# Grouped convolution, dense layer and clamped low-rank experts added to the input

A Trainium2 kernel in raw Bass, and a series of changes to it. Each change is traced through the code, then its result is given.

The kernel loads x in tiles, turns it through `xq` and `xe` with block transposes and a DMA exchange, and convolves it on TensorE with Toeplitz blocks into `conv_ps`. The biased result is turned again into `yT_hi` and `yT_lo` and multiplied by the transposed W (into `z_ps`) and by the low-rank A and B factors (into `side`, then `m_ps`). Every operand of these products is split into a high and a low `F32R` part, and `three` sums three products of these parts. Scalar makes high parts and squares, vector makes low parts, bias adds and the final combination, and GpSimd sorts part of W, adds x and takes the roots. Startup buffers share memory with `x_keep`, `yt`, `zb`, `squares` and the PSUM banks, and explicit semaphores alone order the engines.

## The inputs

The reference program's inputs, by name, type and shape:

~~~text
x: float32 [64, 64, 1024]
cond_128: float32 [64, 128]
fside_S_0: float32 [64]
L0_cond_weight: float32 [64, 16, 9]
L0_cond_c_weight: float32 [64, 128]
L0_ffn_W: float32 [1024, 1024]
L0_ffn_b: float32 [1024]
L0_ffn_A: float32 [8, 1024, 16]
L0_ffn_B: float32 [8, 16, 1024]
L0_ffn_p_scores: float32 [8]
~~~

## The kernel

This version passes the check below.

~~~python
from contextlib import ExitStack
import concourse.bass as bass
from concourse import mybir
F32 = mybir.dt.float32
F32R = mybir.dt.float32r
BF16 = mybir.dt.bfloat16
ALU = mybir.AluOpType
ACT = mybir.ActivationFunctionType
AX_X = mybir.AxisListType.X
P = 128
BANK = 512
C_CLAMP = 0.5
EPS = 1e-6
def build(nc, x, cond, bias, conv_w, cond_w, ffn_w, ffn_b, ffn_a, ffn_bm, p_scores, out):
    N, C, L = x.shape
    CO, CI, K = conv_w.shape
    G = C // CI
    OG = CO // G
    PAD = K // 2
    S = P // CI
    J = L // S
    D = cond.shape[1]
    O = ffn_w.shape[0]
    E, _, R = ffn_a.shape
    ER = E * R
    NB = 4
    W2 = NB * C // P
    NT = NB // W2
    STEPS = N // NB
    XP = L + PAD
    JE = J + 2
    OB = O // P
    H = O // BANK
    SLOTS = 2 * S + S - 1
    Q0 = S // 4
    JB = J // 32
    KT = JB * Q0
    assert KT == S and J == P and OG * S == P and ER == P and S == 2 * PAD and H == 2 and G == NB == 4
    x_tiles = x.rearrange("(t w n) c l -> (t w) (n c) l", w=W2, n=NT)
    out_tiles = out.rearrange("(t w n) c l -> (t w) (n c) l", w=W2, n=NT)
    with ExitStack() as ctx:
        def sb(name, shape, dt=F32):
            return ctx.enter_context(nc.sbuf_tensor(name, shape, dt))
        def sem(name):
            return ctx.enter_context(nc.semaphore(name))
        wt_hi, wt_lo = (sb(f"wt_{h}", [P, S, O], F32R) for h in ("hi", "lo"))
        a_hi, a_lo = (sb(f"a_{h}", [P, S, ER], F32R) for h in ("hi", "lo"))
        pb_hi, pb_lo = (sb(f"pb_{h}", [P, O], F32R) for h in ("hi", "lo"))
        toep_hi, toep_lo = (sb(f"toep_{h}", [P, G, 2, P], F32R) for h in ("hi", "lo"))
        row_add = sb("row_add", [P, G, N])
        b_rows = sb("b_rows", [P, O])
        x_in = sb("x_in", [P, W2, XP])
        x_keep = sb("x_keep", [P, 2, W2, L])
        xq = sb("xq", [P, W2 * L])
        xe = sb("xe", [P, W2 * L])
        xs_hi, xs_lo = (sb(f"xs_{h}", [P, NB, G, JE], F32R) for h in ("hi", "lo"))
        y = sb("y", [P, 2, NB, J])
        yt = sb("yt", [P, 2, NB, J])
        yT_hi, yT_lo = (sb(f"yT_{h}", [P, 2, KT, W2 * P], F32R) for h in ("hi", "lo"))
        u_hi, u_lo = (sb(f"u_{h}", [P, W2 * P], F32R) for h in ("hi", "lo"))
        zb = sb("zb", [P, W2, O])
        squares = sb("squares", [P, O // 2])
        ident = sb("ident", [P, P])
        half = sb("half", [P, 2])
        ssq = sb("ssq", [P, W2, 2])
        norms = sb("norms", [P, W2, 2])
        den = sb("den", [P, W2])
        rden = sb("rden", [P, W2])
        gamma = sb("gamma", [P, W2])
        conv_nat = xe[0:CO, 0:CI * K]
        w_pad = sb("w_pad", [CO, SLOTS, CI])
        cond_nat = xe[0:N, CI * K:CI * K + D]
        cond_w_nat = xe[0:CO, CI * K + D:CI * K + 2 * D]
        w_spare = sb("w_spare", [P, BANK])
        condT = sb("condT", [D, N + CO])
        bias_nat = sb("bias_nat", [1, CO])
        p_nat = sb("p_nat", [1, E])
        p_wide = sb("p_wide", [1, ER])
        ones = sb("ones", [1, N])
        p_col = sb("p_col", [P, 1])
        wide = yt[:, :, :, :].rearrange("p b n j -> p b (n j)").rearrange("p b (g q o) -> p b g q o", g=G, q=S)
        cw_wide, bias_wide = wide[:, 0, :, :, :], wide[0:1, 1, :, :, :]
        a_nat = y[:, :, :, :].rearrange("p c n j -> p (c n j)").rearrange("p (e q r) -> p e q r", e=E, q=S)
        b_nat = zb[:, 1, :]
        w_slots = [zb[:, 0, :], zb[:, 1, :], x_keep[:, 0, 0, :], x_keep[:, 0, 1, :],
                   x_keep[:, 1, 0, :], x_keep[:, 1, 1, :], b_rows[:, :]]
        w_sorted = [v.rearrange("p (k x) -> p k x", k=KT // 2)
                    for v in (w_spare[:, :], squares[:, :], yt[:, 0, :, :].rearrange("p n j -> p (n j)"),
                              yt[:, 1, :, :].rearrange("p n j -> p (n j)"))]
        z_ps = ctx.enter_context(nc.psum_tensor("z_ps", [P, H, BANK], F32))
        m_ps = ctx.enter_context(nc.psum_tensor("m_ps", [P, H, BANK], F32))
        conv_ps = [ctx.enter_context(nc.psum_tensor(f"conv_ps{i}", [P, BANK], F32)) for i in range(3)]
        side = ctx.enter_context(nc.psum_tensor("side", [P, BANK], F32))
        toep_ps, a_ps = conv_ps[0:2], [conv_ps[2], side]
        w_banks = [z_ps[:, 0, :], z_ps[:, 1, :], m_ps[:, 0, :], m_ps[:, 1, :]]
        small_loaded, b_rows_loaded = sem("small_loaded"), sem("b_rows_loaded")
        a_loaded, b_loaded = sem("a_loaded"), sem("b_loaded")
        w_loaded = [sem(f"w_loaded{i}") for i in range(OB)]
        ident_zero, ident_ready, w_pad_zero, w_pad_ready = (
            sem(s) for s in ("ident_zero", "ident_ready", "w_pad_zero", "w_pad_ready"))
        consts_set = sem("consts_set")
        cond_turned, cond_copied, widened, toep_placed, rows_summed, rows_copied = (
            sem(s) for s in ("cond_turned", "cond_copied", "widened", "toep_placed", "rows_summed", "rows_copied"))
        toep_hi_ready, toep_ready = sem("toep_hi_ready"), sem("toep_ready")
        pool_sorted, act_sorted = sem("pool_sorted"), sem("act_sorted")
        w_turned, w_hi_ready, w_ready, w_late_ready = (
            sem(s) for s in ("w_turned", "w_hi_ready", "w_ready", "w_late_ready"))
        a_permuted, a_hi_ready, a_ready, pb_scaled, pb_hi_ready, pb_ready = (
            sem(s) for s in ("a_permuted", "a_hi_ready", "a_ready", "pb_scaled", "pb_hi_ready", "pb_ready"))
        conv_done, u_done, z_done, m_done = sem("conv_done"), sem("u_done"), sem("z_done"), sem("m_done")
        x_edge_hi, x_hi_ready, y_hi_ready, u_hi_ready, squared = (
            sem(s) for s in ("x_edge_hi", "x_hi_ready", "y_hi_ready", "u_hi_ready", "squared"))
        x_ended, x_turned, x_back, x_edge_lo, x_cleared = (
            sem(s) for s in ("x_ended", "x_turned", "x_back", "x_edge_lo", "x_cleared"))
        x_kept, x_lo_ready, conv_biased, y_turned, y_lo_ready, u_lo_ready = (
            sem(s) for s in ("x_kept", "x_lo_ready", "conv_biased", "y_turned", "y_lo_ready", "u_lo_ready"))
        z_biased, gamma_steps, out_ready = sem("z_biased"), sem("gamma_steps"), sem("out_ready")
        z_free, m_free = sem("z_free"), sem("m_free")
        x_added, norms_ready = sem("x_added"), sem("norms_ready")
        exchanged = sem("exchanged")
        x_loaded = [sem(f"x_loaded{w}") for w in range(W2)]
        stored = [[sem(f"stored{s}{w}") for w in range(W2)] for s in range(2)]
        block = ctx.enter_context(nc.Block())
        def steps(engine, step):
            with engine.Fori(0, STEPS // 2 - 1) as pair:
                step(pair * 2 + 1, 1, pair + 1)
                step(pair * 2 + 2, 0, pair + 1)
            step(STEPS - 1, 1, STEPS // 2)
        def is_last(t):
            return isinstance(t, int) and t == STEPS - 1
        def lower(v):
            return v[0:P // 2]
        def x_half(g0):
            return xq[:, :].rearrange("p (a jb g0 jf) -> p a g0 jb jf", jb=JB, g0=2, jf=32)[:, :, g0, :, :]
        x_column0 = lower(xq[:, :].rearrange("p (a jb g0 jf) -> p a g0 jb jf", jb=JB, g0=2, jf=32)[:, :, :, 0, 0])
        def xs_parts(v, g0):
            return v[:, :, :, 0:J].rearrange("p n (gp g0) (jb jf) -> p (n gp) g0 jb jf", g0=2, jf=32)[:, :, g0, :, :]
        def xs_last(v):
            return lower(v[:, :, :, J].rearrange("p n (gp g0) -> p (n gp) g0", g0=2))
        def toep_part(c, q0):
            hi, lo = (v[:, :, c, :].rearrange("p g (qq q0 o) -> p g qq q0 o", qq=4, q0=Q0)[:, :, :, q0, :]
                      for v in (toep_hi, toep_lo))
            nat = toep_ps[c][:, :].rearrange("p (q0 qq g o) -> p q0 g qq o", q0=Q0, qq=4, g=G)
            return hi, lo, nat[:, q0, :, :, :]
        POOL_SORTS, ACT_SORTS = (1, 3, 5, 7, 9, 11, 13), (0, 2, 4, 6, 8, 10, 12, 14, 15)
        def sorted_by(k):
            for sorts, signal in ((POOL_SORTS, pool_sorted), (ACT_SORTS, act_sorted)):
                if k in sorts:
                    return signal, sorts.index(k) + 1
        W_LATE = 2 * OB - 4
        def w_bank(k):
            return w_banks[k % 4 if k < W_LATE else 2 + k % 2]
        def bank_left(k):
            return (w_ready if k < W_LATE else w_hi_ready), k + 1
        def w_whole(k):
            w, a = divmod(k - W_LATE, 2)
            return x_keep[:, 1, w, a * BANK:(a + 1) * BANK].rearrange("p (q o) -> p q o", q=4)
        def w_part(v, k):
            ob, h = divmod(k, 2)
            return v[:, 4 * h:4 * h + 4, ob * P:(ob + 1) * P]
        def sort_w(engine, copy, k):
            ob, h = divmod(k, 2)
            engine.wait_ge(w_loaded[ob], 16)
            if k in (2, 3):
                engine.wait_ge(rows_summed, 1)
            if k >= len(w_sorted):
                engine.wait_ge(w_turned, k - len(w_sorted) + 1)
            for a in range(2):
                jb = 2 * h + a
                part = w_slots[ob % len(w_slots)][:, jb * 32 * S:(jb + 1) * 32 * S].rearrange("p (jf q) -> p q jf", q=S)
                dst = w_sorted[k % len(w_sorted)][:, a * Q0:(a + 1) * Q0, :].rearrange(
                    "p k (qq jf) -> p (k qq) jf", qq=4)
                last = copy(dst, part)
            last.then_inc(sorted_by(k)[0], 1)
        def add_x(engine, f, par, w):
            engine.wait_ge(z_biased, 4 * f + 2 * w + 2)
            engine.tensor_tensor(x_keep[:, par, w, :], x_keep[:, par, w, :], zb[:, w, :],
                                 ALU.add).then_inc(x_added, 1)
        @block.sync
        def _(sp):
            def load_x(tile, w):
                sp.dma_start(x_in[:, w, PAD:XP],
                             x_tiles[bass.ds(tile, 1), :, :].rearrange("a p l -> (a p) l")
                             ).then_inc(x_loaded[w], 16)
            def snapped(value):
                return value if isinstance(value, int) else sp.snap(value)
            def load_w(ob):
                sp.dma_start(w_slots[ob % len(w_slots)], ffn_w[ob * P:(ob + 1) * P, :]).then_inc(w_loaded[ob], 16)
            for w in range(W2):
                sp.sem_inc(stored[1][w], 16)
            for w in range(W2):
                load_x(w, w)
            sp.dma_start(conv_nat, conv_w.rearrange("o i k -> o (i k)")).then_inc(small_loaded, 16)
            sp.dma_start(cond_nat, cond).then_inc(small_loaded, 16)
            sp.dma_start(cond_w_nat, cond_w).then_inc(small_loaded, 16)
            sp.dma_start(bias_nat[:, :], bias.rearrange("(a o) -> a o", a=1)).then_inc(small_loaded, 16)
            sp.dma_start(p_nat[:, :], p_scores.rearrange("(a e) -> a e", a=1)).then_inc(small_loaded, 16)
            for ob in range(len(w_slots)):
                load_w(ob)
                if ob == OB // 2 - 1:
                    sp.dma_start(a_nat, ffn_a.rearrange("e (j q) r -> j e q r", q=S)).then_inc(a_loaded, 16)
            def load_next(t, w):
                tile, turned, kept = (snapped(v) for v in (W2 * t + W2 + w, 4 * t + 2 * w + 2, W2 * t + w + 1))
                sp.wait_ge(x_turned, turned)
                sp.wait_ge(x_kept, kept)
                load_x(tile, w)
            def exchange(t):
                first = isinstance(t, int) and t == 0
                turned, free = (snapped(v) for v in (4 * t + 4, t))
                sp.wait_ge(x_turned, turned)
                if not first:
                    sp.wait_ge(x_back, free)
                for a in range(4):
                    for b in range(4):
                        src = xq[32 * a:32 * a + 32, :].rearrange("p (w b x) -> p w b x", w=W2, b=4)
                        dst = xe[32 * b:32 * b + 32, :].rearrange("p (w a x) -> p w a x", w=W2, a=4)
                        sp.dma_start(dst[:, :, a, :], src[:, :, b, :]).then_inc(exchanged, 16)
            sp.wait_ge(cond_turned, 1)
            sp.wait_ge(w_pad_ready, 1)
            exchange(0)
            sp.wait_ge(w_turned, 2)
            load_w(OB - 1)
            for w in range(W2):
                load_next(0, w)
            sp.wait_ge(w_turned, 4)
            sp.dma_start(b_nat, ffn_bm.rearrange("e r o -> (e r) o")).then_inc(b_loaded, 16)
            sp.wait_ge(w_turned, 14)
            sp.dma_start(b_rows[:, :], ffn_b.rearrange("(a o) -> a o", a=1).partition_broadcast(P)
                         ).then_inc(b_rows_loaded, 16)
            def store(f, par, w):
                tile, whole = (snapped(v) for v in (W2 * f + w, W2 * f + w + 1))
                sp.wait_ge(out_ready, whole)
                sp.dma_start(out_tiles[bass.ds(tile, 1), :, :].rearrange("a p l -> (a p) l"),
                             x_keep[:, par, w, :]).then_inc(stored[par][w], 16)
            exchange(1)
            with sp.Fori(0, STEPS // 2 - 1) as pair:
                for par in (1, 0):
                    t = pair * 2 + (2 - par)
                    for w in range(W2):
                        load_next(t, w)
                    exchange(t + 1)
                    for w in range(W2):
                        store(t - 1, 1 - par, w)
            for w in range(W2):
                store(STEPS - 2, 0, w)
            for w in range(W2):
                store(STEPS - 1, 1, w)
            for w in range(W2):
                sp.wait_ge(stored[0][w], 16 * (STEPS // 2))
                sp.wait_ge(stored[1][w], 16 * (STEPS // 2) + 16)
        WARM0, WARM1, WARM2, WARM3 = 26, 16, 8, 20
        @block.tensor
        def _(pe):
            def three(ps, pairs, first=True, last=True):
                for i, (lh, ll, rh, rl) in enumerate(pairs):
                    for k, (a, b) in enumerate(((lh, rh), (lh, rl), (ll, rh))):
                        mm = pe.matmul(ps, a, b, start=(first and i == 0 and k == 0),
                                       stop=(last and i == len(pairs) - 1 and k == 2))
                return mm
            def conv(t, g):
                first = isinstance(t, int) and t == 0
                if g == 0:
                    pe.wait_ge(x_lo_ready, W2 * t + W2)
                if g == 3:
                    pe.wait_ge(conv_biased, 4 * t + 1)
                elif not first:
                    pe.wait_ge(conv_biased, 4 * t - 4 + (4, 2, 3)[g])
                three(conv_ps[g % 3][:, :].rearrange("p (n j) -> p n j", n=NB),
                      [(toep_hi[:, g, c, :], toep_lo[:, g, c, :],
                        xs_hi[:, :, g, c:c + J], xs_lo[:, :, g, c:c + J]) for c in range(2)]
                      ).then_inc(conv_done, 1)
            def u(f, par):
                pe.wait_ge(y_lo_ready, 4 * f + 4)
                three(side[:, 0:W2 * P],
                      [(a_hi[:, q, :], a_lo[:, q, :], yT_hi[:, par, q, :], yT_lo[:, par, q, :])
                       for q in range(KT)]).then_inc(u_done, 1)
            def z(f, par, w, h, part):
                if part == 0:
                    if h == H - 1:
                        pe.wait_ge(w_late_ready, 4)
                    pe.wait_ge(z_free, 4 * f + 2 * w + h + 1)
                rows, cols = slice(w * P, (w + 1) * P), slice(h * BANK, (h + 1) * BANK)
                mm = three(z_ps[:, h, :],
                           [(yT_hi[:, par, q, rows], yT_lo[:, par, q, rows],
                             wt_hi[:, q, cols], wt_lo[:, q, cols]) for q in (2 * part, 2 * part + 1)],
                           first=(part == 0), last=(part == 3))
                if part == 3:
                    mm.then_inc(z_done, 1)
            def m(f, w):
                if w == 0:
                    pe.wait_ge(pb_ready, 1)
                    pe.wait_ge(u_lo_ready, f + 1)
                pe.wait_ge(m_free, W2 * f + w + 1)
                rows = slice(w * P, (w + 1) * P)
                for h in range(H):
                    cols = slice(h * BANK, (h + 1) * BANK)
                    mm = three(m_ps[:, h, :],
                               [(u_hi[:, rows], u_lo[:, rows], pb_hi[:, cols], pb_lo[:, cols])])
                mm.then_inc(m_done, 1)
            def keep_warm(count):
                for _ in range(count):
                    pe.transpose(w_banks[0][:, 0:P], ident[:, :], ident[:, :])
            pe.wait_ge(ident_ready, 1)
            keep_warm(WARM0)
            pe.wait_ge(small_loaded, 16 * 5)
            pe.transpose(side[:, 0:N], cond_nat, ident[0:N, 0:N])
            pe.transpose(side[:, N:N + CO], cond_w_nat, ident[0:CO, 0:CO]).then_inc(cond_turned, 1)
            keep_warm(WARM1)
            pe.wait_ge(cond_copied, 1)
            pe.wait_ge(widened, 3)
            pe.wait_ge(consts_set, 1)
            for g in range(G):
                pe.matmul(side[:, N * g:N * (g + 1)], cw_wide[:, g, :, :].rearrange("d q o -> d (q o)"),
                          condT[:, 0:N], start=True, stop=False)
                pe.matmul(side[:, N * g:N * (g + 1)],
                          bias_wide[:, g, :, :].rearrange("d q o -> d (q o)"), ones[:, :],
                          start=False, stop=True)
            pe.matmul(a_ps[0][:, 0:2], p_wide[:, :], ones[:, 0:2], start=True, stop=True).then_inc(rows_summed, 1)
            def place_toep(c):
                pe.wait_ge(w_pad_ready, 1)
                for q in range(S):
                    first = S * c + S - 1 - q
                    mm = pe.matmul(toep_ps[c][:, q * CO:(q + 1) * CO],
                                   w_pad[:, first:first + S, :].rearrange("o k i -> o (k i)"),
                                   ident[0:CO, 0:CO], start=True, stop=True)
                mm.then_inc(toep_placed, 1)
            def permute_a(part):
                for jb in (2 * part, 2 * part + 1):
                    for q0 in range(Q0):
                        kt = jb * Q0 + q0
                        cols = slice(kt % 4 * ER, (kt % 4 + 1) * ER)
                        for qq in range(4):
                            mm = pe.matmul(a_ps[part][32 * qq:32 * qq + 32, cols], ident[:, 32 * jb:32 * jb + 32],
                                           a_nat[:, :, 4 * q0 + qq, :], start=True, stop=True)
                mm.then_inc(a_permuted, 1)
            def turn_w(k):
                pe.wait_ge(*sorted_by(k))
                if k >= 4:
                    pe.wait_ge(*bank_left(k - 4 if k < W_LATE else k - 2))
                for a in range(4):
                    tr = pe.transpose(w_bank(k)[:, a * P:(a + 1) * P], w_sorted[k % len(w_sorted)][:, a, :],
                                      ident[:, :])
                tr.then_inc(w_turned, 1)
            for k in range(8):
                turn_w(k)
                if k in (1, 3):
                    place_toep(k // 2)
            pe.wait_ge(a_loaded, 16)
            pe.wait_ge(rows_copied, 1)
            for part in range(2):
                permute_a(part)
            for k in range(8, 2 * OB):
                turn_w(k)
            keep_warm(WARM2)
            pe.wait_ge(toep_ready, 2)
            pe.wait_ge(a_ready, 2)
            for g in range(G):
                conv(0, g)
            keep_warm(WARM3)
            pe.wait_ge(w_ready, W_LATE)
            def step(t, par, turn):
                f, fp = t - 1, 1 - par
                u(f, fp)
                for part in range(4):
                    z(f, fp, 0, 0, part)
                for part in range(3):
                    z(f, fp, 0, 1, part)
                conv(t, 0)
                z(f, fp, 0, 1, 3)
                m(f, 0)
                conv(t, 1)
                z(f, fp, 1, 0, 0)
                conv(t, 2)
                z(f, fp, 1, 0, 1)
                conv(t, 3)
                for part in range(2, 4):
                    z(f, fp, 1, 0, part)
                for part in range(4):
                    z(f, fp, 1, 1, part)
                m(f, 1)
            steps(pe, step)
            u(STEPS - 1, 1)
            for w in range(W2):
                for h in range(H):
                    if (w, h) == (W2 - 1, H - 1):
                        m(STEPS - 1, w)
                    for part in range(4):
                        z(STEPS - 1, 1, w, h, part)
                if w < W2 - 1:
                    m(STEPS - 1, w)
        @block.scalar
        def _(act):
            def copy(dst, src):
                return act.activation(dst, src, ACT.Copy)
            def x_edge_high(t):
                act.wait_ge(x_back, t + 1)
                if not (isinstance(t, int) and t == 0):
                    act.wait_ge(conv_done, 4 * t)
                copy(xs_last(xs_hi), x_column0).then_inc(x_edge_hi, 1)
            def x_high(t, g0):
                act.wait_ge(x_cleared, t + 1)
                copy(xs_parts(xs_hi, g0), x_half(g0)).then_inc(x_hi_ready, 1)
            def y_high(t, par, g):
                act.wait_ge(y_turned, 4 * t + g + 1)
                yv = yT_hi[:, par, :, :].rearrange("p k (n g o) -> p g n k o", n=NB, g=G)
                copy(yv[:, g, :, :, :],
                     yt[:, g % 2, :, :].rearrange("p n (k o) -> p n k o", k=KT)).then_inc(y_hi_ready, 1)
            def u_high(f):
                act.wait_ge(u_done, f + 1)
                copy(u_hi[:, :], side[:, 0:W2 * P]).then_inc(u_hi_ready, 1)
            def square_z(f, w, after_m=False):
                if after_m:
                    act.wait_ge(squared, 4 * f + 2 * w + 1)
                act.wait_ge(z_biased, 4 * f + 2 * w + 2)
                act.activation(squares[:, :].bitcast(BF16), zb[:, w, :], ACT.Square,
                               accum_out=ssq[:, w, 0:1]).then_inc(squared, 1)
            def square_m(f, w, after_z=True):
                act.wait_ge(squared, 4 * f + 2 * w + after_z)
                act.wait_ge(m_done, W2 * f + w + 1)
                act.activation(squares[:, :].bitcast(BF16), m_ps[:, :, :].rearrange("p h c -> p (h c)"), ACT.Square,
                               accum_out=ssq[:, w, 1:2]).then_inc(squared, 1)
            def w_high(k):
                act.wait_ge(w_turned, k + 1)
                if k >= W_LATE:
                    copy(w_whole(k), w_bank(k).rearrange("p (q o) -> p q o", q=4))
                copy(w_part(wt_hi, k), w_bank(k).rearrange("p (q o) -> p q o", q=4)).then_inc(w_hi_ready, 1)
            def sort(k):
                sort_w(act, copy, k)
            def a_high(part):
                act.wait_ge(a_permuted, part + 1)
                copy(a_hi[:, 4 * part:4 * part + 4, :],
                     a_ps[part][:, :].rearrange("p (k x) -> p k x", x=ER)).then_inc(a_hi_ready, 1)
            def bias_conv(g):
                act.wait_ge(conv_done, g + 1)
                if g >= 2:
                    act.wait_ge(y_turned, g - 1)
                for n in range(NB):
                    last = act.activation(y[:, g % 2, n, :], conv_ps[g % 3][:, n * J:(n + 1) * J], ACT.Identity,
                                          bias=row_add[:, g, n:n + 1])
                last.then_inc(conv_biased, 1)
            def toep_high(c):
                act.wait_ge(toep_placed, c + 1)
                for q0 in range(Q0):
                    hi, _, nat = toep_part(c, q0)
                    last = copy(hi, nat)
                last.then_inc(toep_hi_ready, 1)
            act.wait_ge(cond_turned, 1)
            copy(condT[:, :], side[0:D, 0:N + CO]).then_inc(cond_copied, 1)
            act.wait_ge(cond_copied, 1)
            copy(cw_wide[:, :, :, :],
                 condT[:, N:N + CO].rearrange("d (g o) -> d g o", g=G).unsqueeze(2)
                 .to_broadcast([D, G, S, OG])).then_inc(widened, 1)
            act.wait_ge(small_loaded, 16 * 5)
            copy(bias_wide[:, :, :, :],
                 bias_nat[:, :].rearrange("a (g o) -> a g o", g=G).unsqueeze(2)
                 .to_broadcast([1, G, S, OG])).then_inc(widened, 1)
            copy(p_wide[:, :].rearrange("a (e r) -> a e r", e=E),
                 p_nat[:, :].unsqueeze(2).to_broadcast([1, E, R])).then_inc(widened, 1)
            act.wait_ge(w_pad_zero, 1)
            copy(w_pad[:, S - 1:S - 1 + K, :],
                 conv_nat.rearrange("o (i k) -> o k i", k=K)).then_inc(w_pad_ready, 1)
            sort(0)
            act.wait_ge(rows_summed, 1)
            copy(row_add[:, :, :], side[:, 0:G * N].rearrange("p (g n) -> p g n", g=G))
            copy(p_col[:, :], a_ps[0][:, 0:1]).then_inc(rows_copied, 1)
            for ob in range(4):
                sort(2 * ob + 2)
                w_high(2 * ob)
                w_high(2 * ob + 1)
                if ob < 2:
                    toep_high(ob)
            for w in range(W2):
                act.wait_ge(x_loaded[w], 16)
                copy(x_keep[:, 0, w, :], x_in[:, w, PAD:XP]).then_inc(x_kept, 1)
            for part in range(2):
                a_high(part)
            sort(10)
            x_edge_high(0)
            w_high(8)
            x_high(0, 0)
            w_high(9)
            sort(12)
            x_high(0, 1)
            w_high(10)
            w_high(11)
            sort(14)
            w_high(12)
            w_high(13)
            sort(15)
            bias_conv(0)
            bias_conv(1)
            y_high(0, 0, 0)
            bias_conv(2)
            y_high(0, 0, 1)
            w_high(14)
            bias_conv(3)
            y_high(0, 0, 2)
            y_high(0, 0, 3)
            w_high(15)
            act.wait_ge(b_loaded, 16)
            act.activation(b_nat, b_nat, ACT.Copy, scale=p_col[:, :]).then_inc(pb_scaled, 1)
            act.wait_ge(pb_scaled, 1)
            copy(pb_hi[:, :], b_nat).then_inc(pb_hi_ready, 1)
            x_edge_high(1)
            for g0 in range(2):
                x_high(1, g0)
            def step(t, par, turn):
                f = t - 1
                u_high(f)
                square_z(f, 0)
                y_high(t, par, 0)
                square_m(f, 0)
                for g in range(1, G):
                    y_high(t, par, g)
                square_z(f, 1)
                square_m(f, 1)
                if not is_last(t):
                    x_edge_high(t + 1)
                    for g0 in range(2):
                        x_high(t + 1, g0)
            steps(act, step)
            u_high(STEPS - 1)
            square_z(STEPS - 1, 0)
            square_m(STEPS - 1, 0)
            square_m(STEPS - 1, 1, after_z=False)
            square_z(STEPS - 1, 1, after_m=True)
        @block.vector
        def _(dve):
            def rest(dst, whole, high):
                return dve.tensor_tensor(dst, whole, high.bitcast(F32), ALU.subtract)
            def keep_x(t, par, w, stores):
                dve.wait_ge(x_loaded[w], 16 * t + 16)
                dve.wait_ge(stored[par][w], 16 * stores)
                dve.tensor_copy(x_keep[:, par, w, :], x_in[:, w, PAD:XP]).then_inc(x_kept, 1)
            def turn_x(t):
                first = isinstance(t, int) and t == 0
                for w in range(W2):
                    dve.wait_ge(x_loaded[w], 16 * t + 16)
                dve.tensor_copy(x_in[:, :, 0:PAD], x_in[:, :, L:XP]).then_inc(x_ended, 1)
                dve.wait_ge(x_ended, t + 1)
                if not first:
                    dve.wait_ge(x_lo_ready, 2 * t)
                for w in range(W2):
                    rows = x_in[:, w, 0:L].rearrange("p (jb jf sp s0) -> p s0 sp jb jf", jf=32, sp=4, s0=2)
                    turned = xq[:, w * L:(w + 1) * L].rearrange("p (b g0 s0 i) -> p s0 b g0 i", g0=2, s0=2, i=CI)
                    for s0 in range(2):
                        dve.transpose(turned[:, s0, :, :, :], rows[:, s0, :, :, :]).then_inc(x_turned, 1)
            def turn_back(t):
                dve.wait_ge(exchanged, 256 * t + 256)
                dve.transpose(xq[:, :], xe[:, :]).then_inc(x_back, 1)
            def x_edge_low(t):
                dve.wait_ge(x_edge_hi, t + 1)
                rest(xs_last(xs_lo), x_column0, xs_last(xs_hi)).then_inc(x_edge_lo, 1)
                dve.wait_ge(x_edge_lo, t + 1)
                dve.memset(x_column0, 0.0).then_inc(x_cleared, 1)
            def x_low(t, g0):
                dve.wait_ge(x_hi_ready, 2 * t + g0 + 1)
                rest(xs_parts(xs_lo, g0), x_half(g0), xs_parts(xs_hi, g0)).then_inc(x_lo_ready, 1)
            def conv_bias(t, g):
                dve.wait_ge(conv_done, 4 * t + g + 1)
                dve.wait_ge(y_turned, 4 * t + g - 1)
                dve.tensor_tensor(y[:, g % 2, :, :],
                                  conv_ps[g % 3][:, :].rearrange("p (n j) -> p n j", n=NB),
                                  row_add[:, g, bass.ds(t * NB, NB)].unsqueeze(2).to_broadcast([P, NB, J]),
                                  ALU.add).then_inc(conv_biased, 1)
            def turn_y(t, g):
                first = isinstance(t, int) and t == 0
                dve.wait_ge(conv_biased, 4 * t + g + 1)
                if not first or g >= 2:
                    dve.wait_ge(y_lo_ready, 4 * t + g - 1)
                dve.transpose(yt[:, g % 2, :, :].rearrange("p n j -> p (n j)"),
                              y[:, g % 2, :, :].rearrange("p n j -> p (n j)")).then_inc(y_turned, 1)
            def y_low(t, par, g):
                dve.wait_ge(y_hi_ready, 4 * t + g + 1)
                lo, hi = (v[:, par, :, :].rearrange("p k (n g o) -> p g n k o", n=NB, g=G)[:, g, :, :, :]
                          for v in (yT_lo, yT_hi))
                rest(lo, yt[:, g % 2, :, :].rearrange("p n (k o) -> p n k o", k=KT), hi).then_inc(y_lo_ready, 1)
            def biased_turned(t, g):
                conv_bias(t, g)
                turn_y(t, g)
            def u_low(f):
                dve.wait_ge(u_hi_ready, f + 1)
                rest(u_lo[:, :], side[:, 0:W2 * P], u_hi[:, :]).then_inc(u_lo_ready, 1)
            def z_bias(f, w, h):
                dve.wait_ge(z_done, 4 * f + 2 * w + h + 1)
                cols = slice(h * BANK, (h + 1) * BANK)
                dve.tensor_tensor(zb[:, w, cols], z_ps[:, h, :], b_rows[:, cols],
                                  ALU.add).then_inc(z_biased, 1)
                dve.wait_ge(z_biased, 4 * f + 2 * w + h + 1)
                dve.sem_inc(z_free, 1)
            def finish(f, par, w):
                tile = W2 * f + w
                dve.wait_ge(norms_ready, tile + 1)
                dve.tensor_scalar(den[:, w:w + 1], norms[:, w, 1:2], EPS, 1 / C_CLAMP,
                                  ALU.add, ALU.mult).then_inc(gamma_steps, 1)
                dve.wait_ge(gamma_steps, 3 * tile + 1)
                dve.reciprocal(rden[:, w:w + 1], den[:, w:w + 1]).then_inc(gamma_steps, 1)
                dve.wait_ge(gamma_steps, 3 * tile + 2)
                dve.tensor_scalar(gamma[:, w:w + 1], norms[:, w, 0:1], rden[:, w:w + 1], 1.0,
                                  ALU.mult, ALU.min).then_inc(gamma_steps, 1)
                dve.wait_ge(gamma_steps, 3 * tile + 3)
                dve.wait_ge(x_added, tile + 1)
                dve.scalar_tensor_tensor(x_keep[:, par, w, :], m_ps[:, :, :].rearrange("p h c -> p (h c)"),
                                         gamma[:, w:w + 1], x_keep[:, par, w, :],
                                         ALU.mult, ALU.add).then_inc(out_ready, 1)
                dve.wait_ge(out_ready, tile + 1)
                dve.sem_inc(m_free, 1)
            dve.sem_inc(z_free, 2)
            dve.sem_inc(m_free, 1)
            dve.memset(xs_hi[P // 2:P, :, :, J].bitcast(F32), 0.0)
            dve.memset(xs_lo[P // 2:P, :, :, J].bitcast(F32), 0.0)
            dve.memset(half[:, :], 0.5)
            dve.memset(ones[:, :], 1.0).then_inc(consts_set, 1)
            turn_x(0)
            def w_low(k):
                dve.wait_ge(w_hi_ready, k + 1)
                rest(w_part(wt_lo, k), w_bank(k).rearrange("p (q o) -> p q o", q=4),
                     w_part(wt_hi, k)).then_inc(w_ready, 1)
            def a_low(part):
                dve.wait_ge(a_hi_ready, part + 1)
                cols = (slice(None), slice(4 * part, 4 * part + 4))
                rest(a_lo[cols], a_ps[part][:, :].rearrange("p (k x) -> p k x", x=ER), a_hi[cols]
                     ).then_inc(a_ready, 1)
            def toep_low(c):
                dve.wait_ge(toep_hi_ready, c + 1)
                for q0 in range(Q0):
                    hi, lo, nat = toep_part(c, q0)
                    last = rest(lo, nat, hi)
                last.then_inc(toep_ready, 1)
            for k in range(8):
                w_low(k)
                if k in (1, 3):
                    toep_low(k // 2)
            turn_back(0)
            for part in range(2):
                a_low(part)
            x_edge_low(0)
            w_low(8)
            x_low(0, 0)
            w_low(9)
            x_low(0, 1)
            w_low(10)
            w_low(11)
            turn_x(1)
            turn_y(0, 0)
            for g in range(1, G):
                turn_y(0, g)
                y_low(0, 0, g - 1)
            y_low(0, 0, G - 1)
            dve.wait_ge(pb_hi_ready, 1)
            rest(pb_lo[:, :], b_nat, pb_hi[:, :]).then_inc(pb_ready, 1)
            dve.wait_ge(b_rows_loaded, 16)
            dve.wait_ge(w_late_ready, 4)
            turn_back(1)
            x_edge_low(1)
            for g0 in range(2):
                x_low(1, g0)
            def step(t, par, turn):
                f = t - 1
                for w in range(W2):
                    keep_x(t, par, w, turn)
                u_low(f)
                z_bias(f, 0, 0)
                if not is_last(t):
                    turn_x(t + 1)
                biased_turned(t, 0)
                z_bias(f, 0, 1)
                biased_turned(t, 1)
                y_low(t, par, 0)
                biased_turned(t, 2)
                y_low(t, par, 1)
                finish(f, 1 - par, 0)
                biased_turned(t, 3)
                y_low(t, par, 2)
                y_low(t, par, 3)
                z_bias(f, 1, 0)
                z_bias(f, 1, 1)
                if not is_last(t):
                    turn_back(t + 1)
                    x_edge_low(t + 1)
                finish(f, 1 - par, 1)
                if not is_last(t):
                    for g0 in range(2):
                        x_low(t + 1, g0)
            steps(dve, step)
            u_low(STEPS - 1)
            for w in range(W2):
                for h in range(H):
                    z_bias(STEPS - 1, w, h)
                if w == W2 - 1:
                    add_x(dve, STEPS - 1, 1, w)
                finish(STEPS - 1, 1, w)
        @block.gpsimd
        def _(pool):
            def roots(f, w):
                pool.wait_ge(squared, 4 * f + 2 * w + 2)
                pool.tensor_tensor(norms[:, w, :], ssq[:, w, :], half[:, :], ALU.pow).then_inc(norms_ready, 1)
            pool.memset(w_pad[:, :, :], 0.0).then_inc(w_pad_zero, 1)
            pool.memset(ident[:, :], 0.0).then_inc(ident_zero, 1)
            pool.wait_ge(ident_zero, 1)
            pool.affine_select(out=ident[:, :], in_=ident[:, :], compare_op=ALU.not_equal, fill=1.0, base=0,
                               pattern=[[-1, P]], channel_multiplier=1).then_inc(ident_ready, 1)
            for k in POOL_SORTS:
                sort_w(pool, pool.tensor_copy, k)
            for k in range(W_LATE, 2 * OB):
                pool.wait_ge(w_hi_ready, k + 1)
                pool.tensor_tensor(w_part(wt_lo, k), w_whole(k),
                                   w_part(wt_hi, k).bitcast(F32), ALU.subtract).then_inc(w_late_ready, 1)
            pool.wait_ge(consts_set, 1)
            with pool.Fori(0, STEPS // 2 - 1) as pair:
                for par in (1, 0):
                    t = pair * 2 + (2 - par)
                    for w in range(W2):
                        add_x(pool, t - 1, 1 - par, w)
                        roots(t - 1, w)
            for f, par in ((STEPS - 2, 0), (STEPS - 1, 1)):
                for w in range(W2):
                    if (f, w) != (STEPS - 1, W2 - 1):
                        add_x(pool, f, par, w)
                    roots(f, w)
_INS = ["x", "cond_128", "fside_S_0", "L0_cond_weight", "L0_cond_c_weight", "L0_ffn_W", "L0_ffn_b",
        "L0_ffn_A", "L0_ffn_B", "L0_ffn_p_scores"]
def kernel(**inputs):
    import numpy as np
    import concourse.bacc as bacc
    from concourse.bass_utils import run_bass_kernel_spmd
    nc = bacc.Bacc("TRN2", target_bir_lowering=False, num_devices=1)
    arrays, args = {}, []
    for name in _INS:
        a = np.ascontiguousarray(inputs[name])
        arrays[f"in_{name}"] = a
        args.append(nc.dram_tensor(f"in_{name}", a.shape, mybir.dt.from_np(a.dtype), kind="ExternalInput").ap())
    shape = inputs["x"].shape
    out = nc.dram_tensor("out", shape, F32, kind="ExternalOutput").ap()
    build(nc, *args, out)
    r = run_bass_kernel_spmd(nc, [arrays], core_ids=[0])
    return r.results[0]["out"]
~~~

## The check

Each version is built for the chip and then run in the instruction-level simulator with its race detector on. The run must end, and the outputs must be finite and agree with the reference within bounds. A version can fail by a data race (a PSUM bank conflict among them), a semaphore race, a deadlock, NaN or inf, wrong values, a read of memory that it has not written, or a refusal by the build. The simulator fills memory that was never written with NaN and refuses most reads of bytes that still belong to an earlier tile.

## Change 1, to the kernel above

~~~diff
--- before.py
+++ after.py
@@ -149,12 +149,16 @@
                     return signal, sorts.index(k) + 1
         W_LATE = 2 * OB - 4
         def w_bank(k):
-            return w_banks[k % 4 if k < W_LATE else 2 + k % 2]
-        def bank_left(k):
-            return (w_ready if k < W_LATE else w_hi_ready), k + 1
+            return w_banks[k % 4] if k < W_LATE else (w_banks[1:] + [conv_ps[1]])[k - W_LATE]
+        def w_bank_free(k):
+            if k < W_LATE:
+                return w_ready, k - 3
+            return (w_ready, k - 2) if k < 2 * OB - 1 else (conv_biased, 2)
         def w_whole(k):
             w, a = divmod(k - W_LATE, 2)
             return x_keep[:, 1, w, a * BANK:(a + 1) * BANK].rearrange("p (q o) -> p q o", q=4)
+        def w_in_order(k):
+            return w_sorted[k % 4] if k < 2 * OB - 2 else w_whole(k)
         def w_part(v, k):
             ob, h = divmod(k, 2)
             return v[:, 4 * h:4 * h + 4, ob * P:(ob + 1) * P]
@@ -163,12 +167,12 @@
             engine.wait_ge(w_loaded[ob], 16)
             if k in (2, 3):
                 engine.wait_ge(rows_summed, 1)
-            if k >= len(w_sorted):
-                engine.wait_ge(w_turned, k - len(w_sorted) + 1)
+            if k >= 4:
+                engine.wait_ge(w_turned, k - 3 if k < 2 * OB - 2 else W_LATE)
             for a in range(2):
                 jb = 2 * h + a
                 part = w_slots[ob % len(w_slots)][:, jb * 32 * S:(jb + 1) * 32 * S].rearrange("p (jf q) -> p q jf", q=S)
-                dst = w_sorted[k % len(w_sorted)][:, a * Q0:(a + 1) * Q0, :].rearrange(
+                dst = w_in_order(k)[:, a * Q0:(a + 1) * Q0, :].rearrange(
                     "p k (qq jf) -> p (k qq) jf", qq=4)
                 last = copy(dst, part)
             last.then_inc(sorted_by(k)[0], 1)
@@ -248,7 +252,7 @@
             for w in range(W2):
                 sp.wait_ge(stored[0][w], 16 * (STEPS // 2))
                 sp.wait_ge(stored[1][w], 16 * (STEPS // 2) + 16)
-        WARM0, WARM1, WARM2, WARM3 = 26, 16, 8, 20
+        WARM0, WARM1, WARM2, WARM3 = 26, 16, 24, 16
         @block.tensor
         def _(pe):
             def three(ps, pairs, first=True, last=True):
@@ -297,15 +301,15 @@
                     mm = three(m_ps[:, h, :],
                                [(u_hi[:, rows], u_lo[:, rows], pb_hi[:, cols], pb_lo[:, cols])])
                 mm.then_inc(m_done, 1)
-            def keep_warm(count):
+            def keep_warm(bank, count):
                 for _ in range(count):
-                    pe.transpose(w_banks[0][:, 0:P], ident[:, :], ident[:, :])
+                    pe.transpose(bank[:, 0:P], ident[:, :], ident[:, :])
             pe.wait_ge(ident_ready, 1)
-            keep_warm(WARM0)
+            keep_warm(w_banks[0], WARM0)
             pe.wait_ge(small_loaded, 16 * 5)
             pe.transpose(side[:, 0:N], cond_nat, ident[0:N, 0:N])
             pe.transpose(side[:, N:N + CO], cond_w_nat, ident[0:CO, 0:CO]).then_inc(cond_turned, 1)
-            keep_warm(WARM1)
+            keep_warm(w_banks[0], WARM1)
             pe.wait_ge(cond_copied, 1)
             pe.wait_ge(widened, 3)
             pe.wait_ge(consts_set, 1)
@@ -336,10 +340,9 @@
             def turn_w(k):
                 pe.wait_ge(*sorted_by(k))
                 if k >= 4:
-                    pe.wait_ge(*bank_left(k - 4 if k < W_LATE else k - 2))
+                    pe.wait_ge(*w_bank_free(k))
                 for a in range(4):
-                    tr = pe.transpose(w_bank(k)[:, a * P:(a + 1) * P], w_sorted[k % len(w_sorted)][:, a, :],
-                                      ident[:, :])
+                    tr = pe.transpose(w_bank(k)[:, a * P:(a + 1) * P], w_in_order(k)[:, a, :], ident[:, :])
                 tr.then_inc(w_turned, 1)
             for k in range(8):
                 turn_w(k)
@@ -349,15 +352,19 @@
             pe.wait_ge(rows_copied, 1)
             for part in range(2):
                 permute_a(part)
-            for k in range(8, 2 * OB):
+            for k in range(8, W_LATE):
                 turn_w(k)
-            keep_warm(WARM2)
             pe.wait_ge(toep_ready, 2)
+            keep_warm(conv_ps[0], WARM2)
             pe.wait_ge(a_ready, 2)
             for g in range(G):
                 conv(0, g)
-            keep_warm(WARM3)
+                if g < 2:
+                    turn_w(W_LATE + g)
+            for k in (14, 15):
+                turn_w(k)
             pe.wait_ge(w_ready, W_LATE)
+            keep_warm(w_banks[0], WARM3)
             def step(t, par, turn):
                 f, fp = t - 1, 1 - par
                 u(f, fp)
@@ -476,27 +483,25 @@
                 a_high(part)
             sort(10)
             x_edge_high(0)
+            x_high(0, 0)
+            x_high(0, 1)
             w_high(8)
-            x_high(0, 0)
             w_high(9)
             sort(12)
-            x_high(0, 1)
+            bias_conv(0)
             w_high(10)
             w_high(11)
             sort(14)
-            w_high(12)
-            w_high(13)
-            sort(15)
-            bias_conv(0)
             bias_conv(1)
             y_high(0, 0, 0)
+            sort(15)
             bias_conv(2)
             y_high(0, 0, 1)
-            w_high(14)
             bias_conv(3)
             y_high(0, 0, 2)
             y_high(0, 0, 3)
-            w_high(15)
+            for k in range(W_LATE, 2 * OB):
+                w_high(k)
             act.wait_ge(b_loaded, 16)
             act.activation(b_nat, b_nat, ACT.Copy, scale=p_col[:, :]).then_inc(pb_scaled, 1)
             act.wait_ge(pb_scaled, 1)
@@ -632,16 +637,16 @@
                 if k in (1, 3):
                     toep_low(k // 2)
             turn_back(0)
+            x_edge_low(0)
+            for part in range(2):
+                x_low(0, part)
             for part in range(2):
                 a_low(part)
-            x_edge_low(0)
             w_low(8)
-            x_low(0, 0)
             w_low(9)
-            x_low(0, 1)
+            turn_x(1)
             w_low(10)
             w_low(11)
-            turn_x(1)
             turn_y(0, 0)
             for g in range(1, G):
                 turn_y(0, g)
~~~

The change moves the last four W transposes in among and after `conv(0, g)`, gives them new PSUM banks including `conv_ps[1]`, sorts blocks 14 and 15 into `x_keep`, and reorders scalar and vector startup work. Two things are to be checked: whether `conv_ps[1]` is free from `turn_w(15)` until `w_high(15)` has read it, and whether the reordered waits of all engines can be met.

`turn_w(15)` waits for `(conv_biased, 2)`. The second increment comes from `bias_conv(1)`, the reader of what `conv(0, 1)` left in `conv_ps[1]`; `conv(0, 2)` and `conv(0, 3)` use `conv_ps[2]` and `conv_ps[0]`. The next writer of the bank, `conv(1, 1)`, asks only for `conv_biased` 2. On TensorE it stands behind `z(f, fp, 0, 1, part)`, whose part 0 waits for `w_late_ready` 4. GpSimd's fourth increment needs `w_hi_ready` 16, which `w_high(15)` makes after its reads. The bank is held throughout.

On scalar, `x_edge_high(0)` and both `x_high` calls need vector only through `turn_back(0)` and `x_edge_low(0)`, which follow `w_low(7)`. Vector then gives `x_lo_ready` 2 and `a_ready` 2. `turn_w(11)` needs `w_ready` 8, so `conv(0, 0)` runs and `bias_conv(0)` is served.

`turn_w(12)` needs `sort(12)` and `w_ready` 10, both fed from ahead of `bias_conv(0)`. `turn_w(13)` needs `w_low(10)`, behind `turn_x(1)`, whose loads need `x_turned`, `x_kept` and, ahead of them on sync, `exchange(0)` and `w_turned` 2. `sort(14)` and `sort(15)` wait for `w_turned` 12, reached before `conv(0, 0)`; by then blocks 10 and 11 have been sorted out of `w_slots[5]`, the `x_keep` bytes that the two sorts now write. The late `w_high` calls follow both sorts and every `bias_conv`, so no circle forms.

Verdict: it passes the check.

Result: the version passed the check.

## Change 2, on top of change 1

~~~diff
--- before.py
+++ after.py
@@ -525,10 +525,9 @@
                         x_high(t + 1, g0)
             steps(act, step)
             u_high(STEPS - 1)
-            square_z(STEPS - 1, 0)
-            square_m(STEPS - 1, 0)
-            square_m(STEPS - 1, 1, after_z=False)
-            square_z(STEPS - 1, 1, after_m=True)
+            for w in range(W2):
+                square_z(STEPS - 1, w)
+                square_m(STEPS - 1, w)
         @block.vector
         def _(dve):
             def rest(dst, whole, high):
@@ -562,8 +561,10 @@
                 dve.wait_ge(x_hi_ready, 2 * t + g0 + 1)
                 rest(xs_parts(xs_lo, g0), x_half(g0), xs_parts(xs_hi, g0)).then_inc(x_lo_ready, 1)
             def conv_bias(t, g):
+                first = isinstance(t, int) and t == 0
                 dve.wait_ge(conv_done, 4 * t + g + 1)
-                dve.wait_ge(y_turned, 4 * t + g - 1)
+                if not first or g >= 2:
+                    dve.wait_ge(y_turned, 4 * t + g - 1)
                 dve.tensor_tensor(y[:, g % 2, :, :],
                                   conv_ps[g % 3][:, :].rearrange("p (n j) -> p n j", n=NB),
                                   row_add[:, g, bass.ds(t * NB, NB)].unsqueeze(2).to_broadcast([P, NB, J]),
@@ -618,9 +619,11 @@
             dve.memset(ones[:, :], 1.0).then_inc(consts_set, 1)
             turn_x(0)
             def w_low(k):
+                ob, h = divmod(k, 2)
                 dve.wait_ge(w_hi_ready, k + 1)
-                rest(w_part(wt_lo, k), w_bank(k).rearrange("p (q o) -> p q o", q=4),
-                     w_part(wt_hi, k)).then_inc(w_ready, 1)
+                dst = (slice(None), slice(4 * h, 4 * h + 4), slice(ob * P, (ob + 1) * P))
+                rest(wt_lo[dst], w_banks[k % 4].rearrange("p (q o) -> p q o", q=4),
+                     wt_hi[dst]).then_inc(w_ready, 1)
             def a_low(part):
                 dve.wait_ge(a_hi_ready, part + 1)
                 cols = (slice(None), slice(4 * part, 4 * part + 4))
~~~

The change puts the final scalar squares in z-then-m order for each `w`, makes one `conv_bias` wait conditional, and writes out the slices and bank in `w_low`. Two things are to be checked: whether the last `square_z` and `square_m` order their writes of `squares` and reach the `squared` counts `roots` awaits, and whether `w_banks[k % 4]` equals `w_bank(k)` for every `k` given to `w_low`.

Write f for `STEPS - 1`. The four tail calls raise `squared` to 4f+1, 4f+2, 4f+3 and 4f+4 in z, m, z, m order, and `roots` waits for `4 * f + 2 * w + 2`, after both columns of `ssq[:, w, :]`. Each `square_m` waits for the z square before overwriting `squares`. `square_z` for `w = 1` waits for `z_biased` 4f+4. Vector issues that `z_bias` behind `finish` for `w = 0`, which waits for `norms_ready` 2f+1, raised only after `squared` 4f+2. The Trainium skill's page "PSUM — Partial Sum Buffer" calls VectorE's queue strict FIFO, so `square_m` for `w = 0` has ended.

No circle arises: TensorE's `m` for `w = 1` needs `m_free` 2f+2, the initial one plus 2f+1 `finish` calls, and of the squares these need only earlier ones.

`w_low` is called for k = 0 to 11, all below `W_LATE`, which is 12. There `w_bank(k)` returns `w_banks[k % 4]`, and `dst` spells out the slices of `w_part`. `conv_bias` is called only inside `step`, whose t is never 0, so its conditional wait is always issued.

Verdict: it passes the check.

Result: the version passed the check.

## Change 3, on top of change 1

~~~diff
--- before.py
+++ after.py
@@ -167,12 +167,12 @@
             engine.wait_ge(w_loaded[ob], 16)
             if k in (2, 3):
                 engine.wait_ge(rows_summed, 1)
-            if k >= 4:
-                engine.wait_ge(w_turned, k - 3 if k < 2 * OB - 2 else W_LATE)
+            if k >= len(w_sorted):
+                engine.wait_ge(w_turned, k - len(w_sorted) + 1)
             for a in range(2):
                 jb = 2 * h + a
                 part = w_slots[ob % len(w_slots)][:, jb * 32 * S:(jb + 1) * 32 * S].rearrange("p (jf q) -> p q jf", q=S)
-                dst = w_in_order(k)[:, a * Q0:(a + 1) * Q0, :].rearrange(
+                dst = w_sorted[k % len(w_sorted)][:, a * Q0:(a + 1) * Q0, :].rearrange(
                     "p k (qq jf) -> p (k qq) jf", qq=4)
                 last = copy(dst, part)
             last.then_inc(sorted_by(k)[0], 1)
~~~

The change makes `sort_w` write every block to `w_sorted[k % len(w_sorted)]` and wait on `w_turned` at `k - len(w_sorted) + 1`, leaving `turn_w` as it is. Two things are to be checked: whether `turn_w(k)` reads the buffer `sort_w` filled for blocks 14 and 15, and whether the `yt` halves behind `w_sorted` are not in other use when those two sorts write them.

`turn_w(14)` and `turn_w(15)` read `w_in_order(k)`, which for k of 14 and above is `w_whole(k)`: the two halves of `x_keep[:, 1, 1, :]`. `sort_w` now fills `w_sorted[2]` and `w_sorted[3]` instead. That `x_keep` slot is `w_slots[5]` and still holds the unsorted rows of `ob` 5, so both transposes take wrong weights. The bytes are written memory, so this would show only when outputs are compared.

`w_sorted[2]` is `yt[:, 0, :, :]`. Scalar's `sort(14)` writes it after `w_high(11)`, waiting for `w_turned` 14 - 4 + 1 = 11. Vector's `turn_y(0, 0)` writes the same half and waits for `conv_biased` 1, made by `bias_conv(0)`, which scalar issues before `w_high(10)`. Vector's latest other wait on scalar is `w_hi_ready` 12 in `w_low(11)`, made by `w_high(11)`, also ahead of `sort(14)`.

Nothing therefore orders the two writes of `yt[:, 0]`. `sort(15)` and `turn_y(0, 1)` stand the same way, since `bias_conv(1)` precedes `sort(15)`. The collision occurs during startup, before any output can be compared.

Verdict: it fails with a data race.

Result: the version failed with a data race.

~~~text
RaceCondition: Single-core race (core 0)
WRITE(yt) without proper synchronization with prior op WRITE(yt) which is Activation instruction #49, but this WRITE is only synchronized with Activation instructions through #48.
Prior Instruction I-1356 : ACT Activation wait:S[w_turned]>=11 out=[dt.float32@yt_set:[[1024, 128], [1, 256]]] in=[dt.float32@zb_set:[[2048, 128], [1, 8], [8, 32]], 0, 1, 0] func=ActivationFunctionType.Copy 
Current Instruction I-1628 : DVE StreamTranspose wait:S[conv_biased]>=1 out=[dt.float32@yt_set:[[1024, 128], [1, 512]]] in=[dt.float32@y_set:[[1024, 128], [1, 512]]]  update:S[y_turned]++1
~~~
